# A change to a kernel

A Trainium2 kernel in raw Bass. Each change is traced through the code before it is run; then its result is given, and at the end why.

## The inputs

From the reference program:

~~~python
kernel_name = 'mk_decoder_postln_d1_seqx_r4_6a3bc6'
~~~

The reference program's inputs, by name, type and shape:

~~~text
x: float32 [64, 128, 256]
ctx_1024: float32 [64, 128, 256]
L0_attn_Wq: float32 [256, 256]
L0_attn_Wk: float32 [256, 256]
L0_attn_Wv: float32 [256, 256]
L0_attn_Wf: float32 [256, 256]
L0_attn_bf: float32 [256]
L0_attn_Wg: float32 [256, 256]
L0_attn_Wout: float32 [256, 256]
L0_attn_gamma: float32 [256]
L0_attn_beta: float32 [256]
L0_xattn_Wq: float32 [256, 256]
L0_xattn_bq: float32 [256]
L0_xattn_Wk: float32 [256, 256]
L0_xattn_bk: float32 [256]
L0_xattn_Wv: float32 [256, 256]
L0_xattn_bv: float32 [256]
L0_xattn_Wo: float32 [256, 256]
L0_xattn_bo: float32 [256]
L0_ffn_w_gate: float32 [768, 256]
L0_ffn_w_up: float32 [768, 256]
L0_ffn_w_down: float32 [256, 768]
~~~

## The kernel

This version passes the check below. Parts that the changes do not touch are left out, as marked.

~~~python
from contextlib import ExitStack
import concourse.bass as bass
from concourse import mybir
ALU = mybir.AluOpType
ACT = mybir.ActivationFunctionType
AX = mybir.AxisListType
F32 = mybir.dt.float32
F16 = mybir.dt.float16
BF16 = mybir.dt.bfloat16
I16 = mybir.dt.int16
U16 = mybir.dt.uint16
RMAX = bass.bass_isa.ReduceOp.max
P = 128
B, S, D = 64, 128, 256
H, HD = 16, 16
KC = D // P
HALF = 2
HH = H // HALF
FF = 768
FC = FF // P
# ... lines 21 to 27 left out
class Chain:
    def __init__(self, eng, sem, start=0):
        self.eng, self.sem, self.start, self.n = eng, sem, start, 0
    def did(self, ins):
        ins.then_inc(self.sem, 1)
        self.n += 1
    def wait(self):
        self.eng.wait_ge(self.sem, self.start + self.n)
    def wait_apart(self, seen):
        self.wait()
        self.eng.sem_inc(seen, 1)
def wait_if(eng, sem, value):
    if not (isinstance(value, int) and value <= 0):
        eng.wait_ge(sem, value)
def setup_block(nc, t, w):
    with ExitStack() as ctx:
        def sb(name, shape, dt=F32):
            return ctx.enter_context(nc.sbuf_tensor(name, shape, dt))
        def sem(name):
            return ctx.enter_context(nc.semaphore(name))
# ... lines 48 to 60 left out
        ones = sb("ones_row", [1, P])
        tps = [ctx.enter_context(nc.psum_tensor(f"setup_ps{i}", [P, 512], F32)) for i in range(2)]
        loaded = sem("setup_loaded")
        ident_set = sem("ident_set")
        vec = sem("setup_vec")
        quantised = sem("setup_quantised")
        turned = sem("setup_turned")
        taken = sem("setup_taken")
        row_made = sem("setup_row_made")
        NT = 16 // 4 + 2 * FC * KC // 4 + KC * FC // 4
        with nc.Block() as block:
            @block.sync
            def _(sp):
                for i, name in enumerate(XW):
                    sp.dma_start(raw[:, i], w[name].rearrange("(c p) d -> p c d", p=P)).then_inc(loaded, 16)
                sp.dma_start(rawf[:, 0], w["up"].rearrange("(c p) d -> p c d", p=P)).then_inc(loaded, 16)
                sp.dma_start(rawf[:, 1], w["gate"].rearrange("(c p) d -> p c d", p=P)).then_inc(loaded, 16)
                sp.dma_start(rawd[:], w["down"].rearrange("(c p) d -> p c d", p=P)).then_inc(loaded, 16)
# ... lines 79 to 86 stand in the diff
                for dst, src in (("gamma", "gamma"), ("beta", "beta"), ("bq", "bq"), ("bk", "bk")):
                    sp.dma_start(t[dst][:], w[src].rearrange("(c p) -> p c", p=P), allow_slow_non_contiguous=True).then_inc(loaded, 16)
                for dst in ("bv", "bo"):
                    sp.dma_start(t[dst][:], w[dst].partition_broadcast(P)).then_inc(loaded, 16)
                sp.wait_ge(loaded, 16 * 26)
            @block.gpsimd
            def _(pool):
                nc.gpsimd.memset(t["ident"][:], 0.0).then_inc(ident_set, 1)
                pool.wait_ge(ident_set, 1)
                nc.gpsimd.affine_select(out=t["ident"][:], in_=t["ident"][:], compare_op=ALU.not_equal, fill=1.0,
                                        base=0, pattern=[[-1, P]], channel_multiplier=1).then_inc(ident_set, 1)
            @block.vector
            def _(dve):
                V = nc.vector
                c = Chain(dve, vec)
                dve.wait_ge(ident_set, 2)
                dve.wait_ge(loaded, 16 * 26)
                ident = t["ident"]
# ... lines 105 to 111 stand in the diff
                c.did(V.tensor_reduce(t["pick"][:], ident.rearrange("p (g h) -> p h g", h=H), AX.X, ALU.add))
                c.wait()
                c.did(V.tensor_copy(t["pick_b"][:], t["pick"][:].unsqueeze(2).to_broadcast([P, H, P])))
                c.did(V.tensor_scalar(t["bq"][:], t["bq"][:], 1.0 / HD ** 0.5, None, ALU.mult))
                c.did(V.tensor_scalar(t["gamma"][:], t["gamma"][:], 0.5, None, ALU.mult))
                c.did(V.tensor_scalar(t["beta"][:], t["beta"][:], 0.5, None, ALU.mult))
                for s in range(2):
                    c.did(V.memset(t["v1"][:, s, :, :, HD], 1.0))
                for raw_, s_, r_, ci, nch in ((rawf, su, ru, cu, 2 * FC), (rawd, sd, rd, cd, KC)):
                    flat = raw_.rearrange("p a c d -> p (a c d)") if raw_ is rawf else raw_.rearrange("p c d -> p (c d)")
                    blocks = flat.rearrange("p (n q) -> p n q", q=QBLOCK)
                    nb = blocks.shape[1]
                    c.did(V.tensor_reduce(s_[:], blocks, AX.X, ALU.max, apply_absolute_value=True))
                    c.wait()
                    c.did(V.tensor_scalar(s_[:], s_[:], 1.0 / 7.0, TINY, ALU.mult, ALU.max))
                    c.wait()
# ... lines 128 to 130 left out
                    c.wait()
                    c.did(V.reciprocal(ci[:], top[:]))
                    c.did(V.tensor_tensor(blocks, blocks, r_[:].unsqueeze(2).to_broadcast([P, nb, QBLOCK]), ALU.mult))
                    c.wait()
# ... lines 135 to 137 left out
                    c.wait()
                    c.did(V.tensor_tensor(blocks, blocks, s_[:].unsqueeze(2).to_broadcast([P, nb, QBLOCK]), ALU.mult))
                    c.wait()
                dve.sem_inc(quantised, 1)
                n = 0
                def bank():
                    nonlocal n
                    n += 1
                    dve.wait_ge(turned, n)
                    return tps[(n - 1) % 2]
                for i in range(4):
                    src = bank()
                    V.tensor_copy(t["w_x"][:, i].rearrange("p k o -> p (k o)"), src[:]).then_inc(taken, 1)
                for hi, lo in ([(t["w_uh"], t["w_ul"])] * (2 * FC * KC // 4) + [(t["w_dh"], t["w_dl"])] * (KC * FC // 4)):
                    src = bank()
# ... lines 153 to 155 left out
                    c.wait()
                    V.tensor_tensor(l_, src[:], h_, ALU.subtract).then_inc(taken, 1)
                dve.wait_ge(row_made, 1)
                c.did(V.tensor_copy(cdt[:], tps[0][0:1, 0:D]))
                c.wait()
                dve.sem_inc(quantised, 1)
# ... lines 162 to 164 left out
            def _(pe):
                T = nc.tensor
                ident = t["ident"]
# ... lines 168 to 178 left out
                    four([raw[:, i, oc, kc * P:(kc + 1) * P] for kc in range(KC) for oc in range(KC)])
                up = [rawf[:, a, c_, kc * P:(kc + 1) * P] for kc in range(KC) for a in range(2) for c_ in range(FC)]
                for g in range(len(up) // 4):
                    four(up[4 * g:4 * g + 4])
                dn = [rawd[:, oc, c_ * P:(c_ + 1) * P] for c_ in range(FC) for oc in range(KC)]
                for g in range(len(dn) // 4):
                    four(dn[4 * g:4 * g + 4])
                pe.wait_ge(taken, NT)
                for oc in range(KC):
                    m = T.transpose(tps[0][0:1, oc * P:(oc + 1) * P], cdm[:, oc:oc + 1], ident[:])
                m.then_inc(row_made, 1)
# ... lines 190 to 406 stand in the diff
    NV, NG = 4, 2
    with ExitStack() as ctx:
        def sb(name, shape, dt=F32):
            return ctx.enter_context(nc.sbuf_tensor(name, shape, dt))
        def sem(name):
            return ctx.enter_context(nc.semaphore(name))
        def bank(name):
            return ctx.enter_context(nc.psum_tensor(name, [P, 512], F32))
        xs = sb("att_x", [P, 2, 2, D])
        cs = sb("att_ctx", [P, 2, 2, D])
        os_ = sb("att_o", [P, 2, 2, D])
        xT = sb("att_xT", [P, KC, 2 * P])
# ... lines 419 to 428 left out
        kT = sb("att_kT", [P, 2, KC, 2 * P])
        qT = sb("att_qT", [P, KC, 2 * P])
        qm = sb("att_qm", [P, 2, KC, 2, HH, P])
# ... lines 432 to 452 left out
        a_loaded = [sem(f"a_loaded{i}") for i in range(2)]
# ... lines 454 to 457 left out
        q = {n: sem(n) for n in names}
        def steps(eng, step):
            step(0, 0, 0, True, False)
            with eng.Fori(0, (NP - 2) // 2) as j:
                for u in range(2):
                    step(2 * j + 1 + u, (1 + u) % 2, j + u, True, True)
            step(NP - 1, 1, (NP - 2) // 2, True, True)
            step(NP, 0, NP // 2, False, True)
        def has_next(p, front):
            return front and not (isinstance(p, int) and p == NP - 1)
        with nc.Block() as block:
            @block.sync
            def _(sp):
                def load(pair, slot):
                    rows = bass.ds(2 * pair, 2)
                    for dst, src in ((xs, x_d), (cs, ctx_d), (os_, o_d)):
                        sp.dma_start(dst[:, slot], src[rows].rearrange("b t d -> t b d")).then_inc(a_loaded[slot], 16)
# ... lines 475 to 481 left out
            def _(pe):
                T = nc.tensor
                ident = t["ident"]
# ... lines 485 to 492 left out
                def across(bank_, wt, rhs, done):
                    for oc in range(KC):
                        for kc in range(KC):
                            m = T.matmul(bank_[:, oc * 2 * P:(oc + 1) * 2 * P], wt[:, kc, oc * P:(oc + 1) * P],
                                         rhs[:, kc], start=(kc == 0), stop=(kc == KC - 1))
                    m.then_inc(done, 1)
# ... lines 499 to 504 left out
                def scores(n, s, b):
                    for g in range(4):
                        pe.wait_ge(q["s_taken"], 4 * n + g + 1)
                        for m_ in range(4):
                            h = 4 * g + m_
                            m = T.matmul(SB[g % 2][:, m_ * P:(m_ + 1) * P], qm[:, s, h // HH, b, h % HH],
                                         kT[:, s, h // HH, b * P:(b + 1) * P], start=True, stop=True)
                        m.then_inc(q["s_made"], 1)
# ... lines 513 to 548 left out
                def step(p, s, before, front, attn):
# ... lines 550 to 604 left out
                act.sem_inc(q["e_ready"], CR)
# ... lines 606 to 794 left out
def feedforward_block(nc, t, g_d, u_d, out_d):
    TOK = 512
# ... lines 797 to 800 left out
    W = HC * TOK
    I_MULT = 65536.0
    with ExitStack() as ctx:
        def sb(name, shape, dt=F32):
            return ctx.enter_context(nc.sbuf_tensor(name, shape, dt))
        def sem(name):
            return ctx.enter_context(nc.semaphore(name))
# ... lines 808 to 819 left out
        banks = [ctx.enter_context(nc.psum_tensor(f"ff_bank{i}", [P, 512], F32)) for i in range(6)]
# ... lines 821 to 842 left out
                    dve.sem_inc(q["part"], 1)
# ... lines 844 to 850 left out
                        V.tensor_scalar(xi[:, s], t["x2"][:, bass.ds(n * BT, BT), :].rearrange("p b d -> p (b d)"),
                                        one(R_X), None, ALU.mult).then_inc(q["whole"], 1)
# ... lines 853 to 881 left out
                    dve.sem_inc(q["part"], 1)
# ... lines 883 to 894 left out
                def _(pool):
                    pool.wait_ge(q["part"], 1)
                    nc.gpsimd.partition_all_reduce(topa[:, 0:1], top1[:, 0:1], P, RMAX).then_inc(q["all"], 1)
                    pool.wait_ge(q["part"], 2)
                    nc.gpsimd.partition_all_reduce(topa[:], top1[:], P, RMAX).then_inc(q["all"], 1)
# ... lines 900 to 934 left out
                    def keep(n):
                        for part in range(2):
                            act.wait_ge(q["turned"], 4 + 2 * n + part + 1)
                            A.activation(xq[:, bass.ds(n, 1), part].rearrange("p a k n -> p (a k n)"),
                                         turnb[part][:], ACT.Copy).then_inc(q["kept"], 1)
# ... lines 940 to 947 left out
        def middle_sweep(name, a, scratch, pre):
            with ExitStack() as c2:
                def sb2(nm, shape, dt=F32):
                    return c2.enter_context(nc.sbuf_tensor(name + nm, shape, dt))
# ... lines 952 to 961 left out
                    def _(pe):
                        with pe.Fori(0, NT) as n:
                            tile = xq[:, bass.ds(n, 1)].rearrange("p a h k n -> p (a h) k n")
                            for c in range(FC):
                                pe.wait_ge(q["rounded"], n * FC + c + 1)
                                chunk_products(nc.tensor, banks[c], a, c, tile, q["made"])
# ... lines 968 to 1000 left out
                                pool.sem_inc(q["seen"], 1)
# ... lines 1002 to 1029 left out
                        dve.sem_inc(q["part"], 1)
# ... lines 1031 to 1059 left out
                        def load(n, s):
                            sp.dma_start(src[:, s], part(scratch[0], n, s)).then_inc(loaded[s], 16)
                        def store(n, s):
                            sp.wait_ge(q["prod"], 2 + 2 * n + s + 1)
                            sp.dma_start(part(scratch[1], n, s), ob[:, s]).then_inc(stored[s], 16)
# ... lines 1065 to 1081 left out
        with ExitStack() as c4:
            def sb4(nm, shape, dt=F32):
                return c4.enter_context(nc.sbuf_tensor("s4_" + nm, shape, dt))
# ... lines 1085 to 1100 left out
            with nc.Block() as block:
# ... lines 1102 to 1105 left out
                    def load(n, s):
                        sp.dma_start(pin[:, s], u_d[bass.ds(n, 1)].rearrange("a p n -> (a p) n")).then_inc(loaded[s], 16)
                    def store(n, s):
                        sp.wait_ge(q["outs"], BT + BT * (n + 1))
                        sp.dma_start(out_d[bass.ds(n * BT, BT)].rearrange("b t d -> t b d"), ob[:, s]).then_inc(stored[s], 16)
# ... lines 1111 to 1125 left out
                def _(act):
                    A = nc.scalar
# ... lines 1128 to 1133 left out
                    def normed(n, s, before):
                        act.wait_ge(stored[s], 16 * (before + 1))
                        act.wait_ge(q["shift"], n + 1)
                        for b in range(BT):
                            A.activation(ob[:, s, b], y[:, s, b * D:(b + 1) * D], ACT.Identity, bias=nb[:, s, b:b + 1],
                                         scale=rs[:, s, b:b + 1]).then_inc(q["outs"], 1)
# ... lines 1140 to 1148 left out
                def _(pe):
                    T = nc.tensor
                    pe.sem_inc(q["made"], 4)
                    with pe.Fori(0, NT // 2) as j:
                        for u in range(2):
                            n = 2 * j + u
                            pe.wait_ge(q["low"], 4 + 2 * n + 2)
                            for b in range(BT):
                                bank_ = banks[2 * u + b // 2][:, b % 2 * D:(b % 2 + 1) * D]
# ... lines 1158 to 1160 left out
                                for c in range(FC):
                                    at = slice(c * TOK + b * S, c * TOK + (b + 1) * S)
# ... lines 1163 to 1169 left out
                def _(pool):
                    G = nc.gpsimd
                    def add(n, s):
                        pool.wait_ge(q["scaled"], 4 + 2 * n + 2)
                        G.tensor_tensor(y[:, s], y[:, s], t["x2"][:, bass.ds(n * BT, BT), :].rearrange("p b d -> p (b d)"),
                                        ALU.add).then_inc(q["added"], 1)
# ... lines 1176 to 1183 left out
                def _(dve):
# ... lines 1185 to 1202 left out
                    def stats(n, s):
                        c = Chain(dve, q["chain"], n * PER)
                        dve.wait_ge(q["added"], n + 1)
# ... lines 1206 to 1210 left out
                        c.wait()
                        assert c.n == PER
                        V.tensor_scalar(mv[:, s, :, 1], mv[:, s, :, 1], EPS, None, ALU.add).then_inc(q["var"], 1)
                    def shift(n, s):
                        dve.wait_ge(q["rstd"], n + 1)
                        V.scalar_tensor_tensor(nb[:, s], mv[:, s, :, 0], -1.0, rs[:, s], ALU.mult,
                                               ALU.mult).then_inc(q["shift"], 1)
                    def step(n, s, before, first=False, ahead=True):
                        scaled(n, s)
                        if ahead:
                            rounded(n + 2, s, before + 1)
                        stats(n, s)
                        if ahead:
                            low(n + 2, s)
                        shift(n, s)
# ... lines 1226 to 1234 left out
def decoder_layer(nc, x_d, ctx_d, w, out_d):
    with ExitStack() as ctx:
        def sb(name, shape, dt=F32):
            return ctx.enter_context(nc.sbuf_tensor(name, shape, dt))
        NT = B * S // 512
        stats_seen = ctx.enter_context(nc.semaphore("stats_seen"))
        o_d = nc.dram_tensor("rec_scratch", (B, S, D), F32).ap()
        g_d = nc.dram_tensor("gate_scratch", (NT, P, FC * 512), F32).ap()
        u_d = nc.dram_tensor("product_scratch", (NT, P, FC * 512), F32).ap()
        t = {
            "ident": sb("ident", [P, P]), "ident_b": sb("ident_b", [P, P], BF16), "ident_h": sb("ident_h", [P, P], F16),
            "half_pow": sb("half_pow", [P, 4]), "stats_seen": stats_seen,
            "w_uh": sb("w_uh", [P, KC * 2 * FC * P], F16), "w_ul": sb("w_ul", [P, KC * 2 * FC * P], F16),
            "w_dh": sb("w_dh", [P, FC * D], F16), "w_dl": sb("w_dl", [P, FC * D], F16),
            "top_u": sb("top_u", [P, 2 * FC]), "top_d": sb("top_d", [P, D]),
            "x2": sb("x2", [P, B, D]), "x2_top": sb("x2_top", [P, B]),
        }
        with ExitStack() as early:
            def se(name, shape, dt=F32):
# ... lines 1254 to 1261 stand in the diff
                "gamma": se("gamma", [P, KC]), "beta": se("beta", [P, KC]),
                "bq": se("bq", [P, KC]), "bk": se("bk", [P, KC]),
                "bv": se("bv", [P, D]), "bo": se("bo", [P, D]),
                "v1": se("v1", [P, 2, 2, H, HD + 1]),
            })
            setup_block(nc, t, w)
            recurrence_block(nc, t, x_d, o_d)
            attention_block(nc, t, x_d, ctx_d, o_d)
        feedforward_block(nc, t, g_d, u_d, out_d)
NAMES = {
# ... lines 1272 to 1291 left out
~~~

## The check

Each version is built for the chip and then run in the instruction-level simulator with its race detector on. The run must end, and the outputs must be finite and agree with the reference within bounds. A version can fail by a data race, a semaphore race, a deadlock, NaN or inf, wrong values, a read of memory that it has not written, or a refusal by the build. The simulator fills memory that was never written with NaN and refuses most reads of bytes that still belong to an earlier tile.

## Change 1, to the kernel above

~~~diff
--- before.py
+++ after.py
@@ -79,8 +79,7 @@
                 for kc in range(KC):
                     rows = slice(kc * P, (kc + 1) * P)
                     for i, name in enumerate(["q", "k", "v", "f"]):
-                        sp.dma_start(t["w_rec"][:, kc, :, i, :],
-                                     w[name][rows].rearrange("p (h c) -> p h c", h=HALF)).then_inc(loaded, 16)
+                        sp.dma_start(t["w_rec"][:, kc, i, :], w[name][rows]).then_inc(loaded, 16)
                     sp.dma_start(t["w_g"][:, kc, :], w["g"][rows]).then_inc(loaded, 16)
                     sp.dma_start(t["w_out"][:, kc, :], w["out"][rows]).then_inc(loaded, 16)
                 sp.dma_start(t["bf_row"][:], w["bf"].rearrange("(a d) -> a d", a=1)).then_inc(loaded, 16)
@@ -105,7 +104,6 @@
                 c.did(V.tensor_copy(t["ident_b"][:], ident[:]))
                 c.did(V.tensor_copy(t["ident_h"][:], ident[:]))
                 c.did(V.memset(ones[:], 1.0))
-                c.did(V.memset(t["ones64"][:], 1.0))
                 c.did(V.memset(t["half_pow"][:], -0.5))
                 c.did(V.tensor_reduce(t["own"][:], ident.rearrange("p (v d) -> p v d", v=HH), AX.X, ALU.add))
                 c.did(V.memset(t["mparts"][:], 0.0))
@@ -190,217 +188,366 @@
                 pe.wait_ge(quantised, 2)
                 T.matmul(tps[1][:, 0:D], ones[:], cdt[:], start=True, stop=True).then_inc(row_made, 1)
 def recurrence_block(nc, t, x_d, o_d):
-    T = 8
-    NB = S // T
-    XS = 4
-    R = 4
-    KV_POOL = (5,)
-    KV_VECTOR = [h for h in range(HH) if h not in KV_POOL]
-    NPJ = 4
-    IJ = HD * HD
-    KEPT = HH - 1
+    NP = B // 2
+    NC = 4
+    CH = P // NC
+    NR = 4
+    SUB = CH // NR
+    FLOOR = -18.0
+    NE = 3 + NR
+    EXPS = NR + NE - 1
+    TAKES = 7
     with ExitStack() as ctx:
         def sb(name, shape, dt=F32):
             return ctx.enter_context(nc.sbuf_tensor(name, shape, dt))
         def sem(name):
             return ctx.enter_context(nc.semaphore(name))
-        xin = sb("rec_x", [P, XS, D])
-        xT = sb("rec_xT", [P, 2, KC, P])
-        qkv = sb("rec_qkv", [P, 2, T, 3, P])
-        gate = sb("rec_gate", [P, 2, T + 1, P])
-        last = sb("rec_last", [P, IJ * (T + 1)])
-        spread = sb("rec_spread", [P, 2, IJ * (T + 1)])
-        outb = sb("rec_out", [P, 2, T, P])
-        tp = [ctx.enter_context(nc.psum_tensor(f"rec_tp{i}", [P, 512], F32)) for i in range(2)]
-        pj = [ctx.enter_context(nc.psum_tensor(f"rec_pj{i}", [P, 512], F32)) for i in range(NPJ)]
-        x_loaded = [sem(f"x_loaded{i}") for i in range(XS)]
-        x_turned = sem("x_turned")
-        xT_ready = sem("xT_ready")
-        projected = sem("projected")
-        qkvg_ready = sem("qkvg_ready")
-        kv_v = sem("kv_v")
-        kv_g = sem("kv_g")
-        scanned = sem("scanned")
-        gates_spread = sem("gates_spread")
-        carried = sem("carried")
-        sq_made = sem("sq_made")
-        summed = sem("summed")
-        stored = [sem(f"stored{i}") for i in range(2)]
-        zeroed = sem("rec_zeroed")
-        CR = 2
-        o_view = o_d.rearrange("b t (h c) -> h b t c", h=HALF)
-        x2_flat = t["x2"].rearrange("p b d -> p (b d)")
-        def states_row(h):
-            return x2_flat[:, h * IJ * (T + 1):(h + 1) * IJ * (T + 1)] if h < KEPT else last[:]
-        def states(h):
-            return states_row(h).rearrange("p (i j t) -> p i j t", i=HD, j=HD)
-        def over(ap, h, axis, n):
-            ap = ap[:, :, h * HD:(h + 1) * HD].rearrange("p t c -> p c t")
-            return ap.unsqueeze(axis).to_broadcast([P, HD, HD, n])
-        def product_kv(eng, engine, i, slot, h, done):
-            eng.wait_ge(summed, HH * i + h + 1)
-            eng.wait_ge(carried, HH * i + h + 1)
-            eng.wait_ge(qkvg_ready, 2 * (NPJ + T * i + T))
-            engine.tensor_tensor(states(h)[:, :, :, 1:], over(qkv[:, slot, :, 2], h, 2, T), over(qkv[:, slot, :, 1], h, 1, T),
-                                 ALU.mult).then_inc(done, 1)
+        def bank(name):
+            return ctx.enter_context(nc.psum_tensor(name, [P, 512], F32))
+        until = sb("rec_until", [P, P])
+        marks = sb("rec_marks", [P, NR + 3, P])
+        sums_of = sb("rec_sums_of", [P, NE, P], F16)
+        parity = sb("rec_parity", [P, 2])
+        eights = sb("rec_eights", [P, P // SUB])
+        sixteens = sb("rec_sixteens", [P, HH])
+        hidden = sb("rec_hidden", [P, NR])
+        ones_row = sb("rec_ones_row", [1, P])
+        ones_col = sb("rec_ones_col", [P, 1])
+        xs = sb("rec_x", [P, 2, 2, D])
+        xT = sb("rec_xT", [P, KC, 2 * P])
+        kT = sb("rec_kT", [P, 2, KC, 2 * P])
+        qm = sb("rec_qm", [P, 2, KC, 2, 2 * P])
+        v = sb("rec_v", [P, 2, 2 * D])
+        zc = sb("rec_z", [P, 2 * D])
+        ez = sb("rec_ez", [P, 2 * D])
+        nl = sb("rec_nl", [P, 2 * D])
+        nh = sb("rec_nh", [P, 2 * D], F16)
+        nlo = sb("rec_nlo", [P, 2 * D], F16)
+        spare = t["x2"].rearrange("p b d -> p (b d)")
+        cut = [0, 2 * (EXPS - NR) * 2 * D, 2 * EXPS * 2 * D, 2 * EXPS * 2 * D + 2 * H * P]
+        e = spare[:, cut[0]:cut[1]].rearrange("p (s k n) -> p s k n", s=2, k=EXPS - NR)
+        um = spare[:, cut[1]:cut[2]].rearrange("p (s r n) -> p s r n", s=2, r=NR)
+        mt = spare[:, cut[2]:cut[3]].rearrange("p (b h n) -> p b h n", b=2, h=H)
+        wa = sb("rec_wa", [P, 2, 2 * D])
+        tmp = sb("rec_tmp", [P, 2 * H, NR + 2, HD])
+        o = sb("rec_o", [P, 2, 2 * D])
+        F = [bank("rec_f0"), bank("rec_f1")]
+        E = [bank("rec_e0"), bank("rec_e1")]
+        M = [bank("rec_m0"), bank("rec_m1")]
+        O = [bank("rec_o0"), bank("rec_o1")]
+        loaded = [sem(f"rec_loaded{i}") for i in range(2)]
+        stored = [sem(f"rec_stored{i}") for i in range(2)]
+        names = """marked consts consts_ready x_made xT_ready vf_made v_ready z_ready ez_ready lg_ready n_ready q_made q_ready
+            k_made k_ready e_made e_ready w_ready mt_made mt_ready o_made o_taken added out_ready seen""".split()
+        q = {n: sem("rec_" + n) for n in names}
+        def steps(eng, step):
+            step(0, 0, 0, True, False)
+            with eng.Fori(0, (NP - 2) // 2) as j:
+                for u in range(2):
+                    step(2 * j + 1 + u, (1 + u) % 2, j + u, True, True)
+            step(NP - 1, 1, (NP - 2) // 2, True, True)
+            step(NP, 0, NP // 2, False, True)
+        def rows(j):
+            return slice(CH * j, CH * (j + 1))
+        def taken_after(k):
+            return TAKES + min(k, 5) + (2 if k > 5 else 0)
         with nc.Block() as block:
             @block.sync
             def _(sp):
-                for u in range(2):
-                    sp.sem_inc(stored[u], 32)
                 def load(pair, slot):
-                    for k in range(2):
-                        sp.dma_start(xin[k * B:(k + 1) * B, slot, :], x_d[:, bass.ds(pair * 2 + k, 1), :]
-                                     .rearrange("b a d -> b (a d)")).then_inc(x_loaded[slot], 16)
-                def store(i, slot):
-                    sp.wait_ge(summed, HH + HH * (i + 1))
-                    for h in range(HALF):
-                        sp.dma_start(o_view[h][:, bass.ds(i * T, T), :],
-                                     outb[h * B:(h + 1) * B, slot]).then_inc(stored[slot], 16)
-                def load_block(i):
-                    for p in range(XS):
-                        sp.wait_ge(x_turned, CR + XS * (i - 1) + p + 1)
-                        load(XS * i + p, p)
-                for pair in range(XS):
-                    load(pair, pair)
-                load_block(1)
-                with sp.Fori(0, NB // 2 - 1) as j:
+                    sp.dma_start(xs[:, slot], x_d[bass.ds(2 * pair, 2)].rearrange("b t d -> t b d")).then_inc(loaded[slot], 16)
+                def store(pair, slot):
+                    sp.wait_ge(q["out_ready"], pair + 1)
+                    sp.dma_start(o_d[bass.ds(2 * pair, 2)].rearrange("b t d -> t b d"),
+                                 o[:, slot].rearrange("p (b d) -> p b d", b=2)).then_inc(stored[slot], 16)
+                for s in range(2):
+                    sp.sem_inc(stored[s], 16)
+                load(0, 0)
+                load(1, 1)
+                with sp.Fori(0, NP // 2 - 1) as j:
                     for u in range(2):
-                        load_block(2 * j + u + 2)
+                        sp.wait_ge(q["x_made"], 2 * j + u + 1)
+                        load(2 * j + 2 + u, u)
                         store(2 * j + u, u)
-                store(NB - 2, 0)
-                store(NB - 1, 1)
-                for u in range(2):
-                    sp.wait_ge(stored[u], 32 + 16 * NB)
+                store(NP - 2, 0)
+                store(NP - 1, 1)
+                for s in range(2):
+                    sp.wait_ge(stored[s], 16 + 8 * NP)
+            @block.gpsimd
+            def _(pool):
+                G = nc.gpsimd
+                G.memset(until[:], 1.0).then_inc(q["marked"], 1)
+                G.memset(marks[:], 1.0).then_inc(q["marked"], 1)
+                pool.wait_ge(q["marked"], 2)
+                def keep(out, pattern, base):
+                    G.affine_select(out=out, in_=out, compare_op=ALU.is_ge, fill=0.0, base=base, pattern=pattern,
+                                    channel_multiplier=-1).then_inc(q["marked"], 1)
+                keep(until[:], [[1, P]], 0)
+                for r in range(NR):
+                    keep(marks[:, r].rearrange("p (c w) -> p c w", c=NC), [[CH, NC], [0, CH]], SUB * r + SUB // 2 - 1)
+                keep(marks[:, NR].rearrange("p (c w) -> p c w", w=SUB), [[SUB, P // SUB], [0, SUB]], SUB // 2 - 1)
+                keep(marks[:, NR + 1].rearrange("p (c w) -> p c w", c=2), [[2 * CH, 2], [0, 2 * CH]], CH - 1)
+                keep(marks[:, NR + 2], [[0, P]], 2 * CH - 1)
             @block.tensor
             def _(pe):
-                E = nc.tensor
-                pe.sem_inc(x_turned, CR)
-                pe.sem_inc(projected, 3)
-                with pe.Fori(0, NB) as i:
-                    for p in range(T // 2):
-                        pair = i * (T // 2) + p
-                        pe.wait_ge(x_loaded[p % XS], 32 * (i + 1))
-                        pe.wait_ge(xT_ready, pair + 1)
+                T = nc.tensor
+                ident = t["ident"]
+                wr = t["w_rec"]
+                def turn(p, s, before):
+                    pe.wait_ge(loaded[s], 16 * (before + 1))
+                    wait_if(pe, q["k_ready"], p)
+                    for kc in range(KC):
+                        for b in range(2):
+                            m = T.transpose(F[0][:, (2 * kc + b) * P:(2 * kc + b + 1) * P],
+                                            xs[:, s, b, kc * P:(kc + 1) * P], ident[:])
+                    m.then_inc(q["x_made"], 1)
+                def value_gate(p, b):
+                    if b == 0:
+                        wait_if(pe, q["q_ready"], 2 * p)
+                    pe.wait_ge(q["xT_ready"], p + 1)
+                    bank_ = F[1 - b]
+                    for kc in range(KC):
+                        T.matmul(bank_[:], xT[:, kc, b * P:(b + 1) * P], wr[:, kc, 2:4].rearrange("p a d -> p (a d)"),
+                                 start=(kc == 0), stop=False)
+                    T.matmul(bank_[:, D:], ones_row[:], t["bf_row"][:], start=False, stop=True).then_inc(q["vf_made"], 1)
+                def across(p, i, bank_, b, done):
+                    pe.wait_ge(q["v_ready"], 2 * p + b + 1)
+                    pe.wait_ge(q["z_ready"], 2 * p + b + 1)
+                    for oc in range(KC):
                         for kc in range(KC):
-                            m = E.transpose(tp[p % 2][:, kc * P:(kc + 1) * P], xin[:, p % XS, kc * P:(kc + 1) * P],
-                                            t["ident"][:])
-                        m.then_inc(x_turned, 1)
-                        pe.wait_ge(xT_ready, CR + pair + 1)
-                        for k in range(2):
-                            step = i * T + 2 * p + k
-                            pe.wait_ge(qkvg_ready, 2 * step + 2)
-                            for h in range(HALF):
-                                o = pj[(2 * p + k) % NPJ][h * B:(h + 1) * B, :]
-                                for kc in range(KC):
-                                    E.matmul(o, xT[:, p % 2, kc, k * B:(k + 1) * B],
-                                             t["w_rec"][:, kc, h].rearrange("p a c -> p (a c)"),
-                                             start=(kc == 0), stop=False)
-                                m = E.matmul(o[:, 3 * P:], t["ones64"][:], t["bf_row"][:, h * P:(h + 1) * P],
-                                             start=False, stop=True)
-                            m.then_inc(projected, 1)
+                            m = T.matmul(bank_[:, oc * 2 * P:(oc + 1) * 2 * P], wr[:, kc, i, oc * P:(oc + 1) * P],
+                                         xT[:, kc], start=(kc == 0), stop=(kc == KC - 1))
+                    m.then_inc(done, 1)
+                def scores(n, s, b, d):
+                    if b == 0 and d == 0:
+                        pe.wait_ge(q["q_ready"], 2 * n + 2)
+                        pe.wait_ge(q["k_ready"], n + 1)
+                    wait_if(pe, q["mt_ready"], 8 * n + 4 * b + 2 * d)
+                    toks = slice(b * P, (b + 1) * P)
+                    for oc in range(KC):
+                        for u in range(2):
+                            r = rows(2 * d + u)
+                            m = T.matmul(M[u][:, oc * 2 * P:(oc + 1) * 2 * P].rearrange("p (m n) -> p m n", m=2),
+                                         kT[r, s, oc, toks], qm[r, s, oc, :, toks], start=True, stop=True)
+                            if oc == KC - 1:
+                                m.then_inc(q["mt_made"], 1)
+                def exponents(p, s, k):
+                    if k == 0:
+                        pe.wait_ge(q["consts_ready"], 1)
+                        pe.wait_ge(q["n_ready"], 2 * p + 2)
+                        wait_if(pe, q["e_ready"], EXPS * p - 1)
+                    else:
+                        wait_if(pe, q["e_ready"], EXPS * p + (0 if k == 1 else NR + k - 2))
+                    bank_ = E[(s + k) % 2]
+                    for half_ in (nh, nlo):
+                        m = T.matmul(bank_[:], sums_of[:, k], half_[:], start=(half_ is nh), stop=(half_ is nlo))
+                    m.then_inc(q["e_made"], 1)
+                def inside(n, s, b, g):
+                    k = 2 * b + g
+                    if k == 0:
+                        pe.wait_ge(q["w_ready"], 2 + 2 * n + 2)
+                    if g == 0:
+                        pe.wait_ge(q["mt_ready"], 8 * n + 4 * b + 4)
+                    pe.wait_ge(q["o_taken"], TAKES * n + taken_after(k - 2 + 1) if k >= 2 else TAKES * n + 5 + k * 2)
+                    pe.sem_inc(q["seen"], 1)
+                    for h in range(HH):
+                        for c in range(NC):
+                            hd = HH * g + h
+                            m = T.matmul(O[k % 2][rows(c), h * NR * HD:(h + 1) * NR * HD].rearrange("p (r i) -> p r i", r=NR),
+                                         mt[rows(c), b, hd, rows(c)],
+                                         e[rows(c), s, 0:NR, b * D + hd * HD:b * D + (hd + 1) * HD], start=True, stop=True)
+                    m.then_inc(q["o_made"], 1)
+                def before_half(n):
+                    pe.wait_ge(q["o_taken"], TAKES * n + taken_after(3))
+                    pe.sem_inc(q["seen"], 1)
+                    for b in range(2):
+                        for hd in range(H):
+                            at = slice(b * D + hd * HD, b * D + (hd + 1) * HD)
+                            m = T.matmul(O[0][2 * CH:, at], mt[0:2 * CH, b, hd, 2 * CH:], wa[0:2 * CH, 1, at], start=True, stop=True)
+                    m.then_inc(q["o_made"], 1)
+                def before_quarter(n):
+                    pe.wait_ge(q["o_taken"], TAKES * n + taken_after(4))
+                    pe.sem_inc(q["seen"], 1)
+                    for b in range(2):
+                        for hd in range(H):
+                            at = slice(b * D + hd * HD, b * D + (hd + 1) * HD)
+                            for c in (0, 2):
+                                m = T.matmul(O[1][rows(c + 1), at], mt[rows(c), b, hd, rows(c + 1)], wa[rows(c), 0, at],
+                                             start=True, stop=True)
+                    m.then_inc(q["o_made"], 1)
+                def step(p, s, before, front, back):
+                    n, so = p - 1, 1 - s
+                    if front:
+                        turn(p, s, before)
+                    if back:
+                        scores(n, so, 0, 0)
+                    if front:
+                        value_gate(p, 0)
+                    if back:
+                        scores(n, so, 0, 1)
+                    if front:
+                        value_gate(p, 1)
+                    if back:
+                        scores(n, so, 1, 0)
+                    if front:
+                        across(p, 0, F[1], 0, q["q_made"])
+                    if back:
+                        scores(n, so, 1, 1)
+                    if front:
+                        across(p, 1, F[0], 1, q["k_made"])
+                    for k in range(6):
+                        if back:
+                            if k < 4:
+                                inside(n, so, k // 2, k % 2)
+                            elif k == 4:
+                                before_half(n)
+                            else:
+                                before_quarter(n)
+                        if front:
+                            exponents(p, s, k)
+                    if front:
+                        exponents(p, s, 6)
+                steps(pe, step)
             @block.scalar
             def _(act):
                 A = nc.scalar
-                act.sem_inc(xT_ready, CR)
-                act.sem_inc(qkvg_ready, 2 * NPJ)
-                def turn_out(i, p):
-                    pair = i * (T // 2) + p
-                    act.wait_ge(x_turned, CR + pair + 1)
-                    act.wait_ge(projected, 2 * pair + 1)
-                    A.activation(xT[:, p % 2].rearrange("p k n -> p (k n)"), tp[p % 2][:, 0:KC * P],
-                                 ACT.Copy).then_inc(xT_ready, 1)
-                def project_out(i, slot, p):
-                    for s in (2 * p, 2 * p + 1):
-                        act.wait_ge(projected, 3 + T * i + s + 1)
-                        A.activation(qkv[:, slot, s].rearrange("p a c -> p (a c)"), pj[s % NPJ][:, 0:3 * P],
-                                     ACT.Copy).then_inc(qkvg_ready, 1)
-                        A.activation(gate[:, slot, 1 + s], pj[s % NPJ][:, 3 * P:], ACT.Sigmoid).then_inc(qkvg_ready, 1)
-                def carry(i, h):
-                    act.wait_ge(scanned, HH + HH * i + h + 1)
-                    A.activation(states(h)[:, :, :, 0], states(h)[:, :, :, T], ACT.Copy).then_inc(carried, 1)
-                def spread_gates(i, slot, h):
-                    act.wait_ge(qkvg_ready, 2 * (NPJ + T * i + T))
-                    act.wait_ge(scanned, HH * i + HH + h - 1)
-                    A.activation(spread[:, h % 2].rearrange("p (i j t) -> p i j t", i=HD, j=HD),
-                                 over(gate[:, slot], h, 2, T + 1), ACT.Copy).then_inc(gates_spread, 1)
-                def ahead(i, slot):
-                    for h in range(HH):
-                        if h < 2:
-                            turn_out(i + 1, h)
-                        if h == 3:
-                            act.wait_ge(summed, HH * i + HH)
-                        if 3 <= h < 3 + T // 2:
-                            project_out(i + 1, 1 - slot, h - 3)
-                        if h in (3, 4):
-                            turn_out(i + 1, h - 1)
-                        if h < HH - 1:
-                            spread_gates(i, slot, h + 1)
-                        else:
-                            spread_gates(i + 1, 1 - slot, 0)
-                        carry(i, h)
-                act.wait_ge(zeroed, 3)
-                act.sem_inc(carried, HH)
-                turn_out(0, 0)
-                turn_out(0, 1)
-                for p in range(T // 2):
-                    project_out(0, 0, p)
-                    if p + 2 < T // 2:
-                        turn_out(0, p + 2)
-                spread_gates(0, 0, 0)
-                with act.Fori(0, NB // 2 - 1) as j:
-                    for u in range(2):
-                        ahead(2 * j + u, u)
-                ahead(NB - 2, 0)
-                for h in range(HH):
-                    if h < HH - 1:
-                        spread_gates(NB - 1, 1, h + 1)
-                    carry(NB - 1, h)
+                A.preload_act_table_set("natural_log_exp_and_others")
+                def step(p, s, before, front, back):
+                    if not front:
+                        return
+                    act.wait_ge(q["x_made"], p + 1)
+                    A.activation(xT.rearrange("p k n -> p (k n)"), F[0][:], ACT.Copy).then_inc(q["xT_ready"], 1)
+                    act.wait_ge(q["w_ready"], 2 * p) if not isinstance(p, int) or p else None
+                    for b in range(2):
+                        act.wait_ge(q["vf_made"], 2 * p + b + 1)
+                        A.activation(v[:, s, b * D:(b + 1) * D], F[1 - b][:, 0:D], ACT.Copy).then_inc(q["v_ready"], 1)
+                    act.wait_ge(q["z_ready"], 2 * p + 2)
+                    A.activation(ez[:], zc[:], ACT.Exp, scale=-1.0).then_inc(q["ez_ready"], 1)
+                    act.wait_ge(q["ez_ready"], p + 1)
+                    wait_if(act, q["n_ready"], 2 * p)
+                    A.activation(nl[:], ez[:], ACT.Ln, bias=ones_col[:]).then_inc(q["lg_ready"], 1)
+                    act.wait_ge(q["q_made"], p + 1)
+                    for m in range(2):
+                        A.activation(qm[:, s, :, m], F[1].rearrange("p (k n) -> p k n", k=KC), ACT.Copy,
+                                     scale=parity[:, m:m + 1]).then_inc(q["q_ready"], 1)
+                    act.wait_ge(q["k_made"], p + 1)
+                    A.activation(kT[:, s].rearrange("p k n -> p (k n)"), F[0][:], ACT.Copy).then_inc(q["k_ready"], 1)
+                    act.wait_ge(q["o_taken"], TAKES * p if not isinstance(p, int) or p else TAKES)
+                    act.wait_ge(q["e_made"], NE * p + 1)
+                    for r in range(NR):
+                        A.activation(um[:, s, r], E[s][:], ACT.Exp, bias=hidden[:, r:r + 1]).then_inc(q["e_ready"], 1)
+                    for k in range(1, NE):
+                        act.wait_ge(q["e_made"], NE * p + k + 1)
+                        A.activation(e[:, s, k - 1], E[(s + k) % 2][:], ACT.Exp).then_inc(q["e_ready"], 1)
+                act.wait_ge(q["consts_ready"], 1)
+                steps(act, step)
             @block.vector
             def _(dve):
                 V = nc.vector
-                dve.sem_inc(summed, HH)
-                dve.sem_inc(scanned, HH)
-                def kv(j, r, h):
-                    if h in KV_VECTOR:
-                        product_kv(dve, V, R * j + r, r % 2, h, kv_v)
-                def scan(j, r, h):
-                    i = R * j + r
-                    if h in KV_VECTOR:
-                        dve.wait_ge(kv_v, len(KV_VECTOR) * i + KV_VECTOR.index(h) + 1)
-                    else:
-                        dve.wait_ge(kv_g, len(KV_POOL) * i + KV_POOL.index(h) + 1)
-                    dve.wait_ge(carried, HH * i + h + 1)
-                    dve.wait_ge(gates_spread, HH * i + h + 1)
-                    V.tensor_tensor_scan(states_row(h), spread[:, h % 2], states_row(h), 0.0,
-                                         ALU.mult, ALU.add).then_inc(scanned, 1)
-                def total(j, r, h):
-                    dve.wait_ge(sq_made, HH * (R * j + r) + h + 1)
-                    if h == 0:
-                        dve.wait_ge(stored[r % 2], 32 * (R // 2 * j + r // 2 + 1))
-                    V.tensor_reduce(outb[:, r % 2, :, h * HD:(h + 1) * HD].rearrange("p t c -> p c t"),
-                                    states(h)[:, :, :, 1:].rearrange("p i j t -> p i t j"),
-                                    AX.X, ALU.add).then_inc(summed, 1)
-                with dve.Fori(0, NB // R) as j:
-                    for n in range(R * HH + 4):
-                        for stage, late in ((scan, 1), (kv, 0), (total, 4)):
-                            if 0 <= n - late < R * HH:
-                                stage(j, (n - late) // HH, (n - late) % HH)
-            @block.gpsimd
-            def _(pool):
-                G = nc.gpsimd
-                G.memset(gate[:, :, 0], 0.0).then_inc(zeroed, 1)
-                G.memset(x2_flat[:, 0:KEPT * IJ * (T + 1)].rearrange("p (n t) -> p n t", t=T + 1)[:, :, 0], 0.0).then_inc(zeroed, 1)
-                G.memset(last.rearrange("p (n t) -> p n t", t=T + 1)[:, :, 0], 0.0).then_inc(zeroed, 1)
-                with pool.Fori(0, NB // R) as j:
-                    for r in range(R):
-                        i = R * j + r
-                        for h in range(HH):
-                            if h + 2 in KV_POOL:
-                                product_kv(pool, G, i, r % 2, h + 2, kv_g)
-                            pool.wait_ge(carried, HH + HH * i + h + 1)
-                            G.tensor_tensor(states(h)[:, :, :, 1:], states(h)[:, :, :, 1:], over(qkv[:, r % 2, :, 0], h, 1, T),
-                                            ALU.mult).then_inc(sq_made, 1)
+                c = Chain(dve, q["consts"])
+                ident = t["ident"]
+                dve.sem_inc(q["w_ready"], 2)
+                dve.sem_inc(q["o_taken"], TAKES)
+                c.did(V.memset(ones_row[:], 1.0))
+                c.did(V.memset(ones_col[:], 1.0))
+                c.did(V.memset(tmp[:, :, NR:], 0.0))
+                c.did(V.memset(sums_of[:], 0.0))
+                c.did(V.tensor_reduce(sixteens[:], ident.rearrange("p (n w) -> p n w", w=HD), AX.X, ALU.add))
+                c.did(V.tensor_reduce(eights[:], ident.rearrange("p (n w) -> p n w", w=SUB), AX.X, ALU.add))
+                c.wait()
+                c.did(V.tensor_reduce(parity[:], sixteens.rearrange("p (n m) -> p m n", m=2), AX.X, ALU.add))
+                c.did(V.tensor_reduce(hidden[:], eights.rearrange("p (n r) -> p r n", r=NR), AX.X, ALU.add))
+                c.wait()
+                c.did(V.tensor_scalar(hidden[:], hidden[:], -1.0, 300.0, ALU.add, ALU.mult))
+                dve.wait_ge(q["marked"], 2 + 1 + NR + 3)
+                c.did(V.tensor_tensor(sums_of[:, 0], marks[:, NR], until[:], ALU.subtract))
+                for r in range(NR):
+                    upto = slice(0, SUB * (r + 1))
+                    c.did(V.tensor_tensor(sums_of[:, 1 + r].rearrange("p (c w) -> p c w", c=NC)[:, :, upto],
+                                          until.rearrange("p (c w) -> p c w", c=NC)[:, :, upto],
+                                          marks[:, r].rearrange("p (c w) -> p c w", c=NC)[:, :, upto], ALU.subtract))
+                for k, w in ((NR + 1, CH), (NR + 2, 2 * CH)):
+                    parts = [x_.rearrange("p (c m w) -> p c m w", m=2, w=w)
+                             for x_ in (sums_of[:, k], until[:], marks[:, k])]
+                    c.did(V.tensor_tensor(parts[0][:, :, 0], parts[1][:, :, 0], parts[2][:, :, 0], ALU.subtract))
+                    c.did(V.tensor_tensor(parts[0][:, :, 1], parts[2][:, :, 1], parts[1][:, :, 1], ALU.subtract))
+                c.wait()
+                dve.sem_inc(q["consts_ready"], 1)
+                def scores_out(n, b, d):
+                    for u in range(2):
+                        j = 2 * d + u
+                        dve.wait_ge(q["mt_made"], 8 * n + 4 * b + 2 * d + u + 1)
+                        V.tensor_tensor(mt[:, b].rearrange("p (a j m) n -> p j a m n", a=KC, m=2)[:, j],
+                                        M[u].rearrange("p (a m n) -> p a m n", a=KC, m=2),
+                                        until[:].unsqueeze(1).unsqueeze(1).to_broadcast([P, KC, 2, P]),
+                                        ALU.mult).then_inc(q["mt_ready"], 1)
+                def floor(p, b):
+                    if b == 0:
+                        wait_if(dve, q["ez_ready"], p)
+                    dve.wait_ge(q["vf_made"], 2 * p + b + 1)
+                    V.tensor_scalar(zc[:, b * D:(b + 1) * D], F[1 - b][:, D:], FLOOR, None, ALU.max).then_inc(q["z_ready"], 1)
+                def split(p):
+                    dve.wait_ge(q["lg_ready"], p + 1)
+                    wait_if(dve, q["e_made"], NE * p)
+                    V.tensor_copy(nh[:], nl[:]).then_inc(q["n_ready"], 1)
+                    dve.wait_ge(q["n_ready"], 2 * p + 1)
+                    V.tensor_tensor(nlo[:], nl[:], nh[:], ALU.subtract).then_inc(q["n_ready"], 1)
+                def weighted(n, s, part):
+                    if part == 0:
+                        dve.wait_ge(q["e_ready"], EXPS * (n + 1))
+                    out = e[:, s, 0:NR] if part == 0 else wa[:]
+                    src = e[:, s, 0:NR] if part == 0 else e[:, s, NR:]
+                    V.tensor_tensor(out, src, v[:, s].unsqueeze(1).to_broadcast([P, out.shape[1], 2 * D]),
+                                    ALU.mult).then_inc(q["w_ready"], 1)
+                def inside_out(n, s, k):
+                    dve.wait_ge(q["o_made"], 6 * n + k + 1)
+                    if k == 0:
+                        wait_if(dve, q["added"], 2 * n)
+                    V.tensor_tensor(tmp[:, k * HH:(k + 1) * HH, 0:NR], O[k % 2].rearrange("p (h r i) -> p h r i", r=NR, i=HD),
+                                    um[:, s, :, k * HH * HD:(k + 1) * HH * HD].rearrange("p r (h i) -> p h r i", i=HD),
+                                    ALU.mult).then_inc(q["o_taken"], 1)
+                def half_out(n, s):
+                    dve.wait_ge(q["o_made"], 6 * n + 5)
+                    V.tensor_tensor(tmp[2 * CH:, :, NR], O[0][2 * CH:].rearrange("p (h i) -> p h i", i=HD),
+                                    e[2 * CH:, s, NR + 1].rearrange("p (h i) -> p h i", i=HD), ALU.mult).then_inc(q["o_taken"], 1)
+                def quarter_out(n, s):
+                    dve.wait_ge(q["o_made"], 6 * n + 6)
+                    for j in (1, 3):
+                        V.tensor_tensor(tmp[rows(j), :, NR + 1], O[1][rows(j)].rearrange("p (h i) -> p h i", i=HD),
+                                        e[rows(j), s, NR].rearrange("p (h i) -> p h i", i=HD), ALU.mult).then_inc(q["o_taken"], 1)
+                def total(n, s, before):
+                    dve.wait_ge(q["o_taken"], TAKES + TAKES * (n + 1))
+                    V.tensor_tensor(tmp[:, :, 0:3], tmp[:, :, 0:3], tmp[:, :, 3:6], ALU.add).then_inc(q["added"], 1)
+                    out = o[:, s].rearrange("p (h i) -> p h i", i=HD)
+                    dve.wait_ge(stored[s], 16 * (before + 1))
+                    dve.wait_ge(q["added"], 2 * n + 1)
+                    V.tensor_tensor(out, tmp[:, :, 0], tmp[:, :, 1], ALU.add).then_inc(q["added"], 1)
+                    dve.wait_ge(q["added"], 2 * n + 2)
+                    V.tensor_tensor(out, out, tmp[:, :, 2], ALU.add).then_inc(q["out_ready"], 1)
+                def step(p, s, before, front, back):
+                    n, so = p - 1, 1 - s
+                    if back:
+                        scores_out(n, 0, 0)
+                    if front:
+                        floor(p, 0)
+                    if back:
+                        scores_out(n, 0, 1)
+                    if front:
+                        floor(p, 1)
+                    if back:
+                        weighted(n, so, 0)
+                        scores_out(n, 1, 0)
+                        weighted(n, so, 1)
+                        scores_out(n, 1, 1)
+                    if front:
+                        split(p)
+                    if back:
+                        for k in range(4):
+                            inside_out(n, so, k)
+                        half_out(n, so)
+                        quarter_out(n, so)
+                        total(n, so, before if so == 1 else before - 1)
+                steps(dve, step)
 def attention_block(nc, t, x_d, ctx_d, o_d):
     NP = B // 2
     CR = 2
@@ -1254,8 +1401,7 @@
                 return early.enter_context(nc.sbuf_tensor(name, shape, dt))
             t.update({
                 "own": se("own", [P, HH]), "mparts": se("mparts", [P, P // H, H], BF16), "pick": se("pick", [P, H]), "pick_b": se("pick_b", [P, H, P], BF16),
-                "ones64": se("ones64", [1, B]),
-                "w_rec": se("w_rec", [P, KC, HALF, 4, P]),
+                "w_rec": se("w_rec", [P, KC, 4, D]),
                 "bf_row": se("bf_row", [1, D]),
                 "w_g": se("w_g", [P, KC, D]), "w_out": se("w_out", [P, KC, D]),
                 "w_x": se("w_x", [P, 4, KC, D]),
~~~

### Trace

1. The diff, hunk by hunk.
 - Setup loads: `w_rec` is filled as `[:, kc, i, :]`. The DMA count is unchanged.
 - Setup vector: the `ones64` memset goes.
 - `recurrence_block`: a chunked algorithm replaces the scan. It has eight PSUM banks (F, E, M, O, two each), `e`, `um` and `mt` carved from `x2`, slots `xs` and `o`, semaphores `loaded`, `stored` and the `q` family, and a `steps` driver of NP+1 = 33 steps.
 - Table: `ones64` is dropped, and `w_rec` becomes `[P, KC, 4, D]`.

2. Setup. Each kc still issues four weight DMAs plus `w_g` and `w_out`, so `16 * 26` holds. The removed `c.did` lowers `c.n` along with its increment, so the Chain waits follow. In the printed new code `ones64` has no reader.

3. Space. PSUM: 8 banks of [P, 512] F32 fill exactly 8 × 2 KiB. In `x2`, EXPS = 4+7-1 = 10, so the cuts fall at 6144, 10240 and 14336, against 64·256 = 16384 floats. The named SBUF buffers of the block come to about 57 KB, against about 75 KB removed. No growth there.

4. Constants. Are `ones_row`, `hidden` and `parity` seen by PE and ACT only after DVE writes them? ACT begins with `act.wait_ge(q["consts_ready"], 1)`, and `value_gate` waits for `xT_ready`, which ACT raises only after that. Pool's marks number 2+1+4+2 = 9; DVE waits `2 + 1 + NR + 3` = 10. Recount: two memsets, `keep(until)` 1, the loop over NR 4, then marks[NR], [NR+1], [NR+2] 3, which gives 10. The count of 9 was wrong; the wait can be met.

5. Bank F. `turn(p)` waits `k_ready` ≥ p, so F[0] has been drained by the previous kT copy. `value_gate(p,0)` writes F[1] after `q_ready` ≥ 2p. `across` waits for both `v_ready` and `z_ready`, so F[1] and F[0] are drained of v and gate before the next matmul. ACT's v copy and DVE's `floor` may read one F bank together. The Trainium skill's PSUM page says that ACT and DVE reads of one bank and quadrant collide on the chip. This is a possible overlap of two reads; no read changes what the other should see, and its timing is not fixed. It is kept as a secondary risk.

6. Row tiles. `scores` contracts 32 rows into M[u]; u=0 and u=1 use different banks, and the d=1 call waits for `mt_ready` of d=0. `inside` has row tile c writing quadrant c only, so no two row tiles share a bank and quadrant. `before_half` and `before_quarter` write partitions 64-127, and 32-63 with 96-127. Within one call no pair remains that shares a bank and quadrant.

7. Head layout. `kT[r, s, oc]` with r = rows(j) covers two heads, and `parity` zeroes one of them in `qm`. The head index is 8·oc + 2j + m, and `scores_out` writes through `(a j m)`, which is the same index.

8. Bank O. Before tile n, `o_taken` stands at 7+7n. `inside` k=0 waits 7n+5, which is four inside takes and `half_out` of n-1, all the O[0] readers. k=1 waits 7n+7. k=2 waits 7n+8, and `before_half` waits 7n+10, after the k=2 take. `before_quarter` waits 7n+11, after k=3. Each threshold names the last reader of its bank.

9. Bank E. k=0 uses E[s], whose last user was k=5 of the step before; `EXPS * p - 1` covers it. k=1 waits EXPS·p. k=2 waits 10p+4, the four `um` reads of k=0. These thresholds are sound. ACT refills `e[s]` and `um[s]` at step p after `o_taken` ≥ 7p, the completion of tile p-2.

10. Loads of x. `step` calls run p=0 (s=0, before=0); then p=1 (s=1, before=0), p=2 (s=0, before=1), p=3 (s=1, before=1); p=31 (s=1, before=15); p=32 (s=0, before=16). `turn` waits `loaded[s]` ≥ 16(before+1): 16, 16, 32, 32. Each matches its own load, and SP issues load 2 after `x_made` ≥ 1, ahead of store 0.

11. Stores of o. SP does `sp.sem_inc(stored[s], 16)` once per slot, and each `store` adds 16 after `out_ready` ≥ pair+1. So tile n in slot n%2 needs `stored` ≥ 16·(n//2+1): the credit plus every earlier store of that slot. Does `total` ask for that? It waits `dve.wait_ge(stored[s], 16 * (before + 1))`, called with `before if so == 1 else before - 1`.
 - p=1: so=0, n=0, argument -1, wait ≥ 0. Needed is 16. It passes, and the slot is fresh.
 - p=2: j=0, u=1, s=0, so=1, n=1, before = j+u = 1, argument 1, wait `stored[1]` ≥ 32. Needed is 16.

12. Can `stored[1]` reach 32 at that moment? It holds 16 from the credit. The other 16 come from store(1,1), which waits `out_ready` ≥ 2. `out_ready` is raised only by the last add of `total`; it is 1 after tile 0, and its second increment sits after this wait on the same DVE queue. SP waits on DVE, and DVE waits on SP's DMA. No other increment of `stored[1]` is printed in the block, and the semaphore is local to it.

13. Is any other path reached? In the loop `before` is an expression, and `total` waits on it with a plain `dve.wait_ge`, so the wait is emitted. A middle trip, p=16: so=1, n=15, before=8, wait 144, while stores of tiles 1 to 13 give 16+7·16 = 128. The last, p=32: wait 272, while 256 is the most available. Every odd tile asks for its own store. The condition is reversed, since p odd gives n//2 = before and p even gives before-1.

14. Even tiles have the opposite error. At p=3, so=0, n=2, wait `stored[0]` ≥ 16, which the credit alone meets, so `o[:, 0]` may be overwritten while store 0 reads it. That lies after p=2 and is not reached.

15. Does anything stop the run sooner? The steps through p=1 have legal operands and met waits in steps 2 to 10. PE and ACT can go on into step 3 but soon block for want of DVE progress, PE on `mt_ready` and ACT, behind PE, on `vf_made`.

16. Weighing: the wait at p=2 is certain on every schedule. The read-read overlap of step 5 is only possible, and the overwrite of step 14 is unreachable. The forecast is a hang with DVE in `total` for tile 1 and SP in store(1,1).

Verdict before the run: it deadlocks (chance of passing: 3 in 100).

### Result

The version failed with a data race.

~~~text
PsumBankConflict: PSUM bank conflict (core 0): Activation READ(rec_f1) and the earlier DVE READ(rec_f1) both use PSUM bank 1, partitions 0-31, and nothing orders them: the earlier instruction is DVE instruction #74 and engine Activation is only synchronized with DVE instructions through #73.
Prior Instruction I-1934 : DVE TensorScalarPtr wait:S[rec_vf_made]>=1 out=[dt.float32@rec_z_set:[[512, 128], [1, 256]]] in=[dt.float32@rec_f1_set+256:[[512, 128], [1, 256]], -18] op0=AluOpType.max reverse0=False op1=AluOpType.bypass reverse1=False apply_transpose=False is_tensor_scalar_addr=False is_scalar_tensor_tensor=False is_tensor_tensor_scan=False negate_second_output=False  update:S[rec_z_ready]++1
Current Instruction I-1712 : ACT Activation wait:S[rec_vf_made]>=1 out=[dt.float32@rec_v_set:[[1024, 128], [1, 256]]] in=[dt.float32@rec_f1_set:[[512, 128], [1, 256]], 0, 1, 0] func=ActivationFunctionType.Copy  update:S[rec_v_ready]++1
~~~

## Trying a fix

Step 5 found this: DVE #74 is `floor`, Activation is the v copy, both released by `rec_vf_made` at 1 on `rec_f1`. `floor` must wait for `v_ready`, which covers both F banks. Steps 11 to 14's reversed slot condition in `total` is mended too.

~~~diff
--- before.py
+++ after.py
@@ -485,5 +485,5 @@
                     if b == 0:
                         wait_if(dve, q["ez_ready"], p)
-                    dve.wait_ge(q["vf_made"], 2 * p + b + 1)
+                    dve.wait_ge(q["v_ready"], 2 * p + b + 1)
                     V.tensor_scalar(zc[:, b * D:(b + 1) * D], F[1 - b][:, D:], FLOOR, None, ALU.max).then_inc(q["z_ready"], 1)
                 def split(p):
@@ -547,5 +547,5 @@
                         half_out(n, so)
                         quarter_out(n, so)
-                        total(n, so, before if so == 1 else before - 1)
+                        total(n, so, before if so == 0 else before - 1)
                 steps(dve, step)
 def attention_block(nc, t, x_d, ctx_d, o_d):
~~~

`v_ready` at 2p+b+1 follows both the matmuls and ACT's read, and that copy needs `w_ready` only through tile p-2, so no cycle arises. The corrected condition asks tile n for 16·(n//2+1), met by the credit and earlier stores: 16 at p=1 and p=2, 256 at p=32. No buffer grows. A later conflict or a numeric fault could still have been hidden, but the recounted bank thresholds hold, so passing is likely. Chance of passing: 77 in 100.

The patched version passed the check.

The run confirms the order, ACT's copy and then `floor`, and the whole block now ends with right values; the patched version was not run on a chip. The order cures the fault and gives up only the overlap of the two reads. A `z_ready` wait ahead of ACT's copy would be another place to mend. The slot hunk was not tested alone.

## Why change 1 failed

The rule goes by bank and quadrant, not by address, and covers reads against reads, as the Trainium skill's PSUM page says. Before the change ACT alone read the projection banks `pj`, so no two engines read one of them. The second fault's rule: a wait for a free slot must ask for the credit and every earlier store of that slot, and for no store that cannot be issued until the wait has passed.

A chip would be harmed if the reads overlap, which is likely since one increment releases both (not run). The same page measured a ScalarE read with a VectorE read raising `PSUM_COLLISION`, with colliding reads mostly returning wrong data, disjoint columns included.

The trace in hindsight. Step 5 found the pair and then ranked it too low. Its reason, "no read changes what the other should see", is false for colliding reads. That the timing is not fixed is true, but the check asks only whether anything orders the pair. ACT's `z_ready` wait stood after both copies and `floor` had no wait on `v_ready`, so nothing did. Step 15's claim of nothing stopping the run sooner is therefore false, and so is step 16's forecast of a hang: the overlap in time is only possible, as step 16 says, but the missing order is certain at p=0, two steps before the blamed wait.

The hang in steps 11 to 13 recounts correctly, though the failing run never reached it. In the patched version `total` asks for 16 at p=2, and for 32 at p=3, which also closes step 14's overwrite.

To carry over. When a change lets two engines access one PSUM bank in the same 32-partition quadrant, look for a wait, direct or through other waits, that orders the two accesses, since disjoint columns and read-only access do not make the pair safe. Rank such an unordered pair by the first step in which it occurs.
